# Query-times-state multiply of the linear-attention rounds moved from the vector engine to GpSimd

A Trainium2 kernel in raw Bass, reviewed for correctness before it was run.

## The reference

~~~python
import numpy as np
import jax
import jax.numpy as jnp
def _softmax(x, axis=-1):
    return jax.nn.softmax(x, axis=axis)
def _gelu(x):
    return jax.nn.gelu(x, approximate=True)
def _silu(x):
    return jax.nn.silu(x)
def _sigmoid(x):
    return jax.nn.sigmoid(x)
def _layernorm(x, axis=-1, eps=1e-05):
    m = jnp.mean(x, axis=axis, keepdims=True)
    v = jnp.var(x, axis=axis, keepdims=True)
    return (x - m) / jnp.sqrt(v + eps)
def _scatter_add(tgt, idx, src, axis=0):
    return tgt.at[idx].add(src)
def _segment_sum(src, seg, n):
    return jax.ops.segment_sum(src, seg, n)
kernel_name = 'mk_macaron_d1_jaxref_r8_c6a4de'
def setup_inputs(seed: int=0):
    np.random.seed(seed)
    _w = jnp.asarray
    def _L0_attn_setup():
        import jax, jax.numpy as jnp
        import numpy as np
        EPS = 1e-05
        NUM_HEADS = 16
        def _linear_attention(x, Wq, Wk, Wv, Wo, bo):
            B, L, E = x.shape
            H = NUM_HEADS
            D = E // H
            q = (x @ Wq.T).reshape(B, L, H, D)
            k = (x @ Wk.T).reshape(B, L, H, D)
            v = (x @ Wv.T).reshape(B, L, H, D)
            phi_q = jax.nn.elu(q) + 1.0
            phi_k = jax.nn.elu(k) + 1.0
            pq = jnp.moveaxis(phi_q, 1, 0)
            pk = jnp.moveaxis(phi_k, 1, 0)
            vt = jnp.moveaxis(v, 1, 0)
            S0 = jnp.zeros((B, H, D, D), x.dtype)
            z0 = jnp.zeros((B, H, D), x.dtype)
            def step(carry, inp):
                S, z = carry
                pq_t, pk_t, v_t = inp
                S = S + pk_t[..., :, None] * v_t[..., None, :]
                z = z + pk_t
                num = jnp.einsum('bhd,bhde->bhe', pq_t, S)
                den = jnp.sum(pq_t * z, axis=-1, keepdims=True) + EPS
                return ((S, z), num / den)
            (_, _), out = jax.lax.scan(step, (S0, z0), (pq, pk, vt))
            out = jnp.moveaxis(out, 0, 1).reshape(B, L, E)
            return out @ Wo.T + bo
        key = jax.random.key(seed)
        ks = jax.random.split(key, 6)
        B, L, E = (4, 512, 128)
        s = 1.0 / np.sqrt(E)
        return {'x': jax.random.normal(ks[0], (B, L, E), jnp.float32), 'Wq': jax.random.normal(ks[1], (E, E), jnp.float32) * s, 'Wk': jax.random.normal(ks[2], (E, E), jnp.float32) * s, 'Wv': jax.random.normal(ks[3], (E, E), jnp.float32) * s, 'Wo': jax.random.normal(ks[4], (E, E), jnp.float32) * s, 'bo': jnp.zeros((E,), jnp.float32)}
    _L0_attn_in = _L0_attn_setup()
    def _L0_ffn_setup():
        import jax, jax.numpy as jnp
        import numpy as np
        NUM_EXPERTS = 8
        HIDDEN = 128
        FFN = 512
        BATCH = 2
        SEQ = 256
        key = jax.random.key(seed)
        k_x, k_g, k_u, k_d = jax.random.split(key, 4)
        scale_in = 1.0 / np.sqrt(HIDDEN)
        scale_mid = 1.0 / np.sqrt(FFN)
        return {'hidden_states': jax.random.normal(k_x, (BATCH, SEQ, HIDDEN), dtype=jnp.float32), 'Wg': jax.random.normal(k_g, (NUM_EXPERTS, HIDDEN, FFN), dtype=jnp.float32) * scale_in, 'Wu': jax.random.normal(k_u, (NUM_EXPERTS, HIDDEN, FFN), dtype=jnp.float32) * scale_in, 'Wd': jax.random.normal(k_d, (NUM_EXPERTS, FFN, HIDDEN), dtype=jnp.float32) * scale_mid}
    _L0_ffn_in = _L0_ffn_setup()
    _d = {'L0_attn_x': _L0_attn_in['x'], 'L0_attn_Wq': _L0_attn_in['Wq'], 'L0_attn_Wk': _L0_attn_in['Wk'], 'L0_attn_Wv': _L0_attn_in['Wv'], 'L0_attn_Wo': _L0_attn_in['Wo'], 'L0_attn_bo': _L0_attn_in['bo'], 'L0_ffn_Wg': _L0_ffn_in['Wg'], 'L0_ffn_Wu': _L0_ffn_in['Wu'], 'L0_ffn_Wd': _L0_ffn_in['Wd']}
    _x0 = _d['L0_attn_x']
    _d['L0_attn_x'] = jax.random.normal(jax.random.fold_in(jax.random.key(seed), 1), (8, 1024, 128), dtype=_x0.dtype)
    del _x0
    return _d
def reference(L0_attn_x, L0_attn_Wq, L0_attn_Wk, L0_attn_Wv, L0_attn_Wo, L0_attn_bo, L0_ffn_Wg, L0_ffn_Wu, L0_ffn_Wd):
    def _L0_attn_ref(x, Wq, Wk, Wv, Wo, bo):
        import jax, jax.numpy as jnp
        import numpy as np
        EPS = 1e-05
        NUM_HEADS = 16
        def _linear_attention(x, Wq, Wk, Wv, Wo, bo):
            B, L, E = x.shape
            H = NUM_HEADS
            D = E // H
            q = (x @ Wq.T).reshape(B, L, H, D)
            k = (x @ Wk.T).reshape(B, L, H, D)
            v = (x @ Wv.T).reshape(B, L, H, D)
            phi_q = jax.nn.elu(q) + 1.0
            phi_k = jax.nn.elu(k) + 1.0
            pq = jnp.moveaxis(phi_q, 1, 0)
            pk = jnp.moveaxis(phi_k, 1, 0)
            vt = jnp.moveaxis(v, 1, 0)
            S0 = jnp.zeros((B, H, D, D), x.dtype)
            z0 = jnp.zeros((B, H, D), x.dtype)
            def step(carry, inp):
                S, z = carry
                pq_t, pk_t, v_t = inp
                S = S + pk_t[..., :, None] * v_t[..., None, :]
                z = z + pk_t
                num = jnp.einsum('bhd,bhde->bhe', pq_t, S)
                den = jnp.sum(pq_t * z, axis=-1, keepdims=True) + EPS
                return ((S, z), num / den)
            (_, _), out = jax.lax.scan(step, (S0, z0), (pq, pk, vt))
            out = jnp.moveaxis(out, 0, 1).reshape(B, L, E)
            return out @ Wo.T + bo
        return _linear_attention(x, Wq, Wk, Wv, Wo, bo)
    def _L0_ffn_ref(hidden_states, Wg, Wu, Wd):
        import jax, jax.numpy as jnp
        import numpy as np
        NUM_EXPERTS = 8
        HIDDEN = 128
        FFN = 512
        BATCH = 2
        SEQ = 256
        B, S, H = hidden_states.shape
        x = hidden_states.reshape(-1, H)
        def expert_step(acc, w):
            wg, wu, wd = w
            h = jax.nn.silu(x @ wg) * (x @ wu)
            return (acc + h @ wd, None)
        acc, _ = jax.lax.scan(expert_step, jnp.zeros_like(x), (Wg, Wu, Wd))
        return acc.reshape(B, S, H)
    x = L0_attn_x
    x = x + 0.5 * _L0_ffn_ref(_layernorm(x, axis=-1), L0_ffn_Wg, L0_ffn_Wu, L0_ffn_Wd)
    x = x + _L0_attn_ref(_layernorm(x, axis=-1), L0_attn_Wq, L0_attn_Wk, L0_attn_Wv, L0_attn_Wo, L0_attn_bo)
    x = x + 0.5 * _L0_ffn_ref(_layernorm(x, axis=-1), L0_ffn_Wg, L0_ffn_Wu, L0_ffn_Wd)
    return x
_drawn_inputs = setup_inputs
def setup_inputs(seed=0):
    import zlib
    import numpy as np
    out = dict(_drawn_inputs(seed))
    spreads = {'L0_attn_bo': (0.0, 0.1)}
    factors = {'L0_attn_Wq': 4.188}
    for name, (base, spread) in spreads.items():
        noise = np.random.default_rng([zlib.crc32(name.encode()), seed]).standard_normal(out[name].shape)
        drawn = base * np.exp(spread * noise) if base else spread * noise
        out[name] = jnp.asarray(drawn.astype(out[name].dtype))
    for name, factor in factors.items():
        out[name] = (out[name] * factor).astype(out[name].dtype)
    return out
~~~

## The kernel before

This version passed the check below.

Parts that the change does not touch are left out, as marked.

~~~python
from collections import defaultdict
from contextlib import ExitStack
import concourse.bass as bass
from concourse import mybir
P = 128
F32 = mybir.dt.float32
F16 = mybir.dt.float16
I32 = mybir.dt.int32
ALU = mybir.AluOpType
ACT = mybir.ActivationFunctionType
AX = mybir.AxisListType
LN_EPS = 1e-5
ATT_EPS = 1e-5
HEADS = 16
W_EXP = 4
MIN_EXP = 40
H_EXP = 2 * (7 + W_EXP + 1) - 15
EXP_MASK = 0x7F800000
LAG = 4
PACE = 10
ATT_STEP = 102
NORM_LEAD = 18
SPARE = 680
def macaron_program(nc, x_d, wq_d, wk_d, wv_d, wo_d, bo_d, wg_d, wu_d, wd_d, out_d):
    B, L, E = x_d.shape
    X, _, FF = wg_d.shape
    D = E // HEADS
    T = 512
    TT = T // P
    BB = L // T
    NB = B * BB
    SL = FF // P
    NC = X * SL
    NP = 4
    NU_A = NC // NP
    assert E == P and BB == 2 and FF % P == 0 and L % T == 0 and X % NP == 0
    MAXIMA = [(0, "w_scale", 1), (0, "w_max", (0, 2)), (1, "w_max", (0, 3)), (2, "w_max", (1, 1)), (3, "w_max", (1, 2)),
              (4, "w_max", (1, 3)), (4, "w_diag", 2), (5, "w_scale", 2),
              (7, "w_max", (2, 1)), (8, "w_max", (2, 2)), (9, "w_max", (2, 3)), (9, "w_diag", 3), (10, "w_scale", 3),
              (14, "h_scales", 0)]
    WARM = (22, 4, 9)
    SPREADS = [(0, 1), (7, 2), (12, 3)]
    LATE = {("d", 0): 1, ("d", 1): 5, ("g", 2): 6, ("u", 2): 6, ("g", 3): 7, ("u", 3): 8, ("d", 2): 11}
    VECTOR_LOW = {(w, x): SL * x + v for w, v in (("g", -5), ("u", -4), ("d", 1)) for x in range(4 - (w == "d"), X)}
# ... lines 45 to 49 left out
    NS = len(segs)
    NU = NS * NC
    assert B == 8 and len(seg_of) == 2 * NB
    pe_at, act_at, dve_at, pool_at, sp_at = (defaultdict(list) for _ in range(5))
    load, pair, held = defaultdict(int), {}, {}
    def room(t, n):
# ... lines 56 to 63 left out
        return share
    def vector(t, kind, i, n, two=False):
        while True:
            share = room(t, n)
            if share and not (two and any(pair.get(u) == "pool" for u in share)):
                break
            t += 1
# ... lines 71 to 76 left out
        return end + (SPARE - load[end] < 192)
    def gpsimd(t, kind, i, units):
        while any(t + k in pair for k in range(units)):
            t += 1
# ... lines 81 to 83 left out
    def take(t, kind, i, then=None):
        while t in held or t + 1 in held or (then and room(t + 1, T + 64) is None):
            t += 1
        held[t] = held[t + 1] = (kind, i)
        pe_at[t].append((kind, i))
        if then:
            vector(t + 1, then, i, T + 64)
        return t
    normed = {"": 0, "att_": 0}
    def layer_norm(t, i, of):
        t = vector(t, of + "stats", i, SPARE)
        t = vector(t, of + "aggr", i, SPARE // 2)
        pool_at[t].append((of + "rstd", i))
        t = vector(t + 2, of + "shift", i, 64)
        t = max(t, normed[of])
        for j in range(TT):
            act_at[t + j].append((of + "norm", TT * i + j))
        act_at[t + TT].append((of + "hi", i))
        t = vector(t + TT + 1, of + "lo", i, T + 64)
        sp_at[t].append((of + "T", i))
        normed[of] = t
        return t + 1
    load.update({t: -(T + 64) for t in range(NC)})
    for x in range(X):
        for w, lead in (("g", -6), ("u", -5), ("d", 0)):
            t = LATE.get((w, x), max(SL * x + lead, 0))
            if x or w == "d":
                act_at[t].append(("w" + w + "_hi", x))
                if (w, x) in VECTOR_LOW:
                    dve_at[VECTOR_LOW[w, x]].append(("w" + w + "_lo", x))
                    load[VECTOR_LOW[w, x]] += SPARE
                else:
                    pool_at[t].append(("w" + w + "_lo", x))
    for t, kind, i in MAXIMA:
# ... lines 118 to 133 left out
    for i, w in enumerate("qkvo"):
        t = take(t + 2, "watt_T", i)
        act_at[t + 1].append(("watt_copy", i))
        if w != "o":
            t = vector(t + 2, "watt_max", i, SPARE)
            t = take(t + 1, "watt_spread", i, "watt_scale")
            act_at[t + 3].append(("watt_hi", i))
            vector(t + 4, "watt_lo", i, 256)
    def att_head(b, at):
        for j, a in enumerate(blocks_of(b)):
            t = layer_norm(max(at + 8 * j, NC * (seg_of[1, a] + 1) + LAG + 4), a, "att_")
            gpsimd(t, "x_bias", a, 1)
            t = take(t + 3, "proj_k", a)
            act_at[t + 1].append(("k_evac", a))
            t = take(t + 2, "proj_q", a)
            act_at[t + 1].append(("q_evac", a))
            t = take(t + 2, "proj_v", a)
            act_at[t + 1].append(("v_evac", a))
        t += 2
        while (t - LAG + 4) % NC < 8 or any(load[t + k] or act_at[t + k] for k in range(1, 4)):
            t += 1
        act_at[t].append(("exp", b))
        load.update({t + k: SPARE for k in range(1, 4)})
        exp_at.append(t)
        t += 4
        for a in blocks_of(b):
            t = vector(t, "phi_k", a, T + 64, True)
        sp_at[t].append(("store_k", b))
        for a in blocks_of(b):
            t = vector(t, "phi_q", a, T + 64, True)
        sp_at[t].append(("store_q", b))
        begin = t
        for a in blocks_of(b):
            t = vector(t, "z_scan", a, 2 * T + 64, True)
            z = gpsimd(t, "q_z", a, 1)
        return begin, z
    def att_rounds(b, stored, t, before, rounds):
        begin = v = max(stored + 2, rounds)
        sp_at[t].append(("den_store", b))
        t = max(t + 2, before)
        sp_at[t].append(("den_load", b))
        recip = vector(vector(t + 3, "den", b, L + 64), "recip", b, 9 * P)
        sp_at[recip].append(("rden_store", b))
        sp_at[recip + 2].append(("rden_load", b))
        recip += 6
        for d in range(D):
            r = b * D + d
            v = gpsimd(max(v, begin + PACE * d), "k_v", r, 2)
            if d > 1:
                pool_at[v - 2].append(("num_add", r - 1))
            sp_at[max(v - 6, stored)].append(("k_rep", r))
            sp_at[max(v - 6, stored)].append(("q_rep", r))
            for j in range(BB):
                v = vector(v, "kv_scan", BB * r + j, 2 * T + 64, True)
            for j in range(BB):
                v = vector(v, "q_state", BB * r + j, T + 64, True)
        pool_at[v + 1].append(("num_add", r))
        u = v + 4
        t = max(u, recip)
        for a in blocks_of(b):
            t = vector(t, "att_out", a, T + 64, True)
        for a in blocks_of(b):
            t = take(t + 1, "wo", a, "att_resid")
        assert t + 2 <= NC * seg_of[2, b * BB] - NORM_LEAD
        return t, u
    exp_at, heads, ends = [], [], (0, 0)
    for b in range(B + 1):
        if b < B:
            heads.append(att_head(b, NC + LAG + 4 + ATT_STEP * b))
        if b:
            ends = att_rounds(b - 1, *heads[b - 1], *ends)
    FIRST, LAST = -1, NU + LAG + 8
    down_in = defaultdict(list)
    later = {}
    for n in range(NU):
        later[n + LAG] = n + LAG + (n % NC == 0 or n == NU_A)
    for t in exp_at:
        later.update({t - 3: t + 1, t - 2: t + 1, t - 1: t + 2, t: t + 2})
    for n in range(NU):
        down_in[max(later[n + LAG], max(down_in, default=0))].append(n)
    consumer = {"norm_T": "lo", "out_T": "resid", "proj_k": "k_evac", "proj_q": "q_evac",
                "proj_v": "v_evac", "wo": "att_resid", "watt_T": "watt_copy",
                "watt_spread": "watt_scale", "spread": "w_scale"}
    turns = [("norm_T", 0), ("spread", 0)]
    turns += [held[t] for t in sorted(held) if held.get(t - 1) != held[t]]
    turn = {use: i for i, use in enumerate(turns)}
    with ExitStack() as ctx:
        def sb(name, shape, dt=F32):
            return ctx.enter_context(nc.sbuf_tensor(name, shape, dt))
        wg_hi, wg_lo = sb("wg_hi", [P, NC * P], F16), sb("wg_lo", [P, NC * P], F16)
        wu_hi, wu_lo = sb("wu_hi", [P, NC * P], F16), sb("wu_lo", [P, NC * P], F16)
        wd_hi, wd_lo = sb("wd_hi", [P, NC * P], F16), sb("wd_lo", [P, NC * P], F16)
        x_tok = sb("x_tok", [P, NB * TT, E])
        n_raw = NC * P
        NR = 3
        names = [("k_act", L), ("k_lin", L), ("q_act", L), ("q_lin", L), ("v_T", 2 * L), ("rden", L), ("num", L),
                 ("k_rep", NR * L), ("q_rep", NR * L), ("kv", NR * L)]
        arena = sb("arena", [P, max(3 * n_raw, sum(n for _, n in names))])
        raw_g, raw_u, raw_d = (arena[:, i * n_raw:(i + 1) * n_raw] for i in range(3))
        part, at = {}, 0
        for name, n in names:
            part[name] = arena[:, at:at + n]
            at += n
        ka, kl, qa, ql = part["k_act"], part["k_lin"], part["q_act"], part["q_lin"]
        v_T, rden, num = part["v_T"], part["rden"], part["num"]
        def ring(name, i):
            return part[name][:, i % NR * L:(i % NR + 1) * L]
        NHF = 4
        def h_sb(n):
            return arena[:, 3 * n_raw + n % NHF * T:3 * n_raw + (n % NHF + 1) * T]
        silu_sb = sb("silu_sb", [P, 3, T])
        NH = 8
        h_hi, h_lo = sb("h_hi", [P, NH, T], F16), sb("h_lo", [P, NH, T], F16)
        down_sb = sb("down_sb", [P, T])
        NX = 2
# ... lines 249 to 273 left out
        G, U, DN, Q, K, V = (0, 2), (1, 3), (4, 5), 6, 7, 8
# ... lines 275 to 281 left out
        psum = [ctx.enter_context(nc.psum_tensor(f"bank{i}", [P, T], F32)) for i in range(8)]
        NG, NUP = 3, 3
        gate_ps, up_ps, down_ps, misc_ps = psum[0:3], psum[3:6], psum[6], psum[7]
        rep_d = nc.dram_tensor("rep_scratch", (B, 2, P, L), F32, kind="Internal").ap()
        term_d = nc.dram_tensor("term_scratch", (B, D, P, P), F32, kind="Internal").ap()
        rden_d = nc.dram_tensor("rden_scratch", (B, HEADS, L), F32, kind="Internal").ap()
        sems = {}
        def sem(name):
            if name not in sems:
                sems[name] = ctx.enter_context(nc.semaphore(name))
# ... lines 292 to 302 left out
        def by_vector(w, x):
            return x == 0 and w != "d" or (w, x) in VECTOR_LOW
        def low_of(w, x):
            return sem(f"w{w}_lo" if by_vector(w, x) else f"w{w}_lo_pool")
        def low_count(w, x):
            return sum(by_vector(w, y) == by_vector(w, x) for y in range(x + 1))
        SPREAD = [(0, 2), (4, 1), (2, 2), (5, 1)]
# ... lines 310 to 313 left out
        def _(sp):
# ... lines 315 to 317 left out
            def load_w(w, i):
                pair = slice(i * X // NP, (i + 1) * X // NP)
                if w < 2:
                    sp.dma_start(piece(w, i).rearrange("p (x f) -> p x f", f=FF),
                                 (wg_d, wu_d)[w][pair, :, :].rearrange("x e f -> e x f")).then_inc(sem(f"w{w}_in{i}"), 16)
                else:
                    sp.dma_start(piece(w, i).rearrange("p (c e) -> p c e", e=E),
                                 wd_d[pair, :, :].rearrange("x (j p) e -> p (x j) e", p=P)).then_inc(sem(f"w{w}_in{i}"), 16)
# ... lines 326 to 336 left out
            for n in range(FIRST, LAST):
                for kind, i in sp_at[n]:
# ... lines 339 to 358 left out
                    elif kind == "k_rep":
                        b, d = divmod(i, D)
                        sp.wait_ge(sem("store_k"), 16 * (b + 1))
                        if i >= NR:
                            sp.wait_ge(sem("k_v"), BB * (i - NR + 1))
                        src = rep_d[b, 0, :, :].rearrange("(h d) t -> h d t", d=D)[:, d:d + 1, :]
                        sp.dma_start(ring("k_rep", i), src.to_broadcast([HEADS, D, L])).then_inc(sem(f"k_rep{i % NR}"), 16)
                    elif kind == "q_rep":
                        b, d = divmod(i, D)
                        sp.wait_ge(sem("store_q"), 16 * (b + 1))
                        if i >= NR:
                            sp.wait_ge(sem("q_state"), BB * (i - NR + 1))
                        src = rep_d[b, 1, :, :].rearrange("(h d) t -> h d t", d=D)[:, d:d + 1, :]
                        sp.dma_start(ring("q_rep", i), src.to_broadcast([HEADS, D, L])).then_inc(sem(f"q_rep{i % NR}"), 16)
                    elif kind == "den_store":
                        sp.wait_ge(sem("q_z"), BB * (i + 1))
# ... lines 375 to 396 left out
        def _(pe):
# ... lines 398 to 402 left out
            def spread(i):
                pe.wait_ge(sem("w_diag"), i + 1)
                take_turn("spread", i)
                for j in range(SPREAD[i][1]):
                    made = pe.matmul(misc_ps[:, cols(j, P)], ones[:, :], max_diag[:, j, :], start=True, stop=True)
                made.then_inc(sem("spread"), 1)
            def norm_T():
# ... lines 410 to 413 left out
            def gate(n):
                s, c = divmod(n, NC)
                i, bank = s % NX, gate_ps[n % NG]
                if n == 0:
                    pe.wait_ge(sem("lo"), 1)
                elif c == 0:
                    pe.wait_ge(sem(f"xn_T{i}"), 16 * ((s - 1) // NX + 1 if i else s // NX))
                if s == 0 and c % SL == 0:
                    pe.wait_ge(low_of("g", c // SL), low_count("g", c // SL))
                if n >= NG:
                    pe.wait_ge(sem("silu"), n - NG + 1)
                pe.matmul(bank[:, :], wg_hi[:, cols(c, P)], xn_hi[:, i, :], start=True, stop=False)
                pe.matmul(bank[:, :], wg_hi[:, cols(c, P)], xn_lo[:, i, :], start=False, stop=False)
                pe.matmul(bank[:, :], wg_lo[:, cols(c, P)], xn_hi[:, i, :], start=False, stop=True).then_inc(sem("gate"), 1)
            def up(n):
                s, c = divmod(n, NC)
# ... lines 430 to 437 left out
                pe.matmul(bank[:, :], wu_hi[:, cols(c, P)], xn_lo[:, i, :], start=False, stop=False)
                pe.matmul(bank[:, :], wu_lo[:, cols(c, P)], xn_hi[:, i, :], start=False, stop=True).then_inc(sem("up"), 1)
            def down(n):
                s, c = divmod(n, NC)
                i = n % NH
                pe.wait_ge(sem("h_lo"), n - NC + 1) if n >= NC else pe.wait_ge(sem("h_lo_first"), n + 1)
                if s == 0 and c % SL == 0:
                    pe.wait_ge(low_of("d", c // SL), low_count("d", c // SL))
# ... lines 446 to 468 left out
            for n in range(FIRST, LAST):
# ... lines 470 to 478 left out
                for kind, i in pe_at[n]:
# ... lines 480 to 498 left out
                    elif kind == "wo":
# ... lines 500 to 502 left out
                        for t in range(TT):
                            made = pe.matmul(misc_ps[:, cols(t, P)], num[:, cols(i % BB * TT + t, P)], watt_t[3][:, :],
                                             start=True, stop=True)
                        made.then_inc(sem("wo"), 1)
                    elif kind == "watt_T":
                        pe.wait_ge(sem(f"watt_in{i}"), 16)
# ... lines 509 to 516 left out
        def _(act):
# ... lines 518 to 520 left out
            def weight_high(w, hi, raw, of, x):
                late = int(x >= X // NP)
                act.wait_ge(sem("w_scale"), (1, 3)[late] if w != "d" else (2, 4)[late])
                act.activation(hi[:, cols(x, FF)], raw[:, cols(x, FF)], ACT.Copy, scale=scale[of[late]]
                               ).then_inc(sem(f"w{w}_hi"), 1)
# ... lines 526 to 531 left out
            def high(n):
                act.wait_ge(sem("h"), n + 1)
                if n >= NH:
                    act.wait_ge(sem("down"), n - NH + 1)
                act.activation(h_hi[:, n % NH, :], up_ps[n % NUP][:, :] if n >= NC else h_sb(n), ACT.Copy).then_inc(sem("h_hi"), 1)
            def down_evac(e):
                act.wait_ge(sem("down"), NC * e if e else NU_A)
                if e:
                    act.wait_ge(sem("out_T"), e)
# ... lines 541 to 551 left out
            for n in range(FIRST, LAST):
# ... lines 553 to 560 left out
                for kind, i in act_at[n]:
# ... lines 562 to 573 left out
                    elif kind == "hi":
                        act.wait_ge(sem("norm"), TT * (i + 1))
                        if i >= 3:
                            act.wait_ge(sem(f"xn_T{i % NX}"), 16 * ((i - 3) // NX + 1 if i % NX else (i - 2) // NX))
                        act.activation(half_tok[:, i % 2, 0, :], xn_tok[:, 0, :], ACT.Copy).then_inc(sem("hi"), 1)
                    elif kind == "att_norm":
                        a, t = divmod(i, TT)
                        if t == 0:
                            act.wait_ge(sem("att_shift"), a + 1)
# ... lines 583 to 590 left out
                    elif kind == "k_evac":
                        b, j = divmod(i, BB)
                        act.wait_ge(sem("proj_k"), i + 1)
                        if b:
# ... lines 595 to 599 left out
                    elif kind == "q_evac":
                        b, j = divmod(i, BB)
                        act.wait_ge(sem("proj_q"), i + 1)
                        if b:
# ... lines 604 to 607 left out
                    elif kind == "v_evac":
                        b, j = divmod(i, BB)
                        act.wait_ge(sem("proj_v"), i + 1)
                        if b > 1:
# ... lines 612 to 622 left out
                    elif kind == "watt_hi":
                        act.wait_ge(sem("watt_scale"), i + 1)
                        act.activation(watt_hi[i][:, :], watt_t[i][:, :], ACT.Copy, scale=scale[Q + i]
                                       ).then_inc(sem("watt_hi"), 1)
        @block.vector
        def _(dve):
            def norm_stats(blk, k, out):
# ... lines 630 to 640 left out
            def norm_shift(k, done, value, out):
                dve.wait_ge(sem(done), value)
                dve.scalar_tensor_tensor(shift[:, k, :], mean_var[:, k, :, 0], -1.0, rstd[:, k, :], ALU.mult, ALU.mult
                                         ).then_inc(sem(out), 1)
            def piece_max(w, i, to):
                dve.wait_ge(sem(f"w{w}_in{i}"), 16)
                dve.tensor_reduce(to, piece(w, i), AX.X, ALU.max, apply_absolute_value=True).then_inc(sem("w_max"), 1)
            def diagonal(i):
                k, m = SPREAD[i]
                dve.wait_ge(sem("w_max"), (2, 3, 9, 12)[i])
                if i > 1:
                    parts = amax_part[:, 0:2, :] if m == 2 else amax_part[:, 2:3, :]
                    dve.tensor_reduce(cells(0, k, m), parts, AX.X, ALU.max).then_inc(sem("w_row"), 1)
                    dve.wait_ge(sem("w_row"), i - 1)
                if i:
                    dve.wait_ge(sem("spread"), i)
                for j in range(m):
                    made = dve.tensor_scalar(max_diag[:, j, :], ident[:, :], amax_row[k + j], None, ALU.mult)
                made.then_inc(sem("w_diag"), 1)
            def take_scale(k, m, out):
# ... lines 661 to 667 left out
                dve.wait_ge(sem("scale_step"), chain["scale"])
                dve.tensor_scalar(cells(4, k, m), cells(2, k, m), 2.0 ** -MIN_EXP, 2.0 ** -W_EXP, ALU.max, ALU.mult
                                  ).then_inc(sem("scale_step"), 1)
                chain["scale"] += 1
# ... lines 672 to 676 left out
            def group_scales(z):
                dve.wait_ge(sem("w_scale"), 1 + 2 * z)
                dve.tensor_scalar(h_first[z], scale[G[z]], 2.0 ** -H_EXP, None, ALU.mult)
                dve.tensor_scalar(gu_unscale[z], unscale[G[z]], unscale[U[z]], 0.5 * 2.0 ** H_EXP, ALU.mult, ALU.mult
                                  ).then_inc(sem("h_first"), 1)
            def group_out(z):
                dve.wait_ge(sem("w_scale"), 2 + 2 * z)
                dve.wait_ge(sem("h_first"), z + 1)
                dve.tensor_tensor(out_scale[z], gu_unscale[z], unscale[DN[z]], ALU.mult).then_inc(sem("out_scale"), 1)
            def weight_low(w, hi, lo, raw, of, x):
                dve.wait_ge(sem(f"w{w}_hi"), x + 1)
                dve.scalar_tensor_tensor(lo[:, cols(x, FF)], raw[:, cols(x, FF)], scale[of[x >= X // NP]], hi[:, cols(x, FF)],
                                         ALU.mult, ALU.subtract).then_inc(low_of(w, x), 1)
            def h(n):
                dve.wait_ge(sem("silu"), n + 1)
# ... lines 692 to 696 left out
                if NHF <= n < NC:
                    dve.wait_ge(sem("h_lo_first"), n - NHF + 1)
                dve.scalar_tensor_tensor(up_ps[n % NUP][:, :] if n >= NC else h_sb(n), silu_sb[:, n % 3, :], (h_scale if n >= NC else h_first)[group(n)],
                                         up_ps[n % NUP][:, :],
                                         ALU.mult, ALU.mult).then_inc(sem("h"), 1)
            def low(n):
                dve.wait_ge(sem("h_hi"), n + 1)
# ... lines 704 to 723 left out
            for n in range(FIRST, LAST):
# ... lines 725 to 728 left out
                for kind, i in dve_at[n]:
# ... lines 730 to 740 left out
                    elif kind == "w_scale":
                        weight_scale(i)
                        if i == 2:
                            group_scales(1)
                        else:
                            group_out(i // 2)
                    elif kind == "h_scales":
# ... lines 748 to 752 left out
                        for z in range(2):
                            made = dve.tensor_scalar(h_scale[z], out_scale[z], out_rec, h_first[z], ALU.mult, ALU.mult)
                        made.then_inc(sem("h_scales"), 1)
                    elif kind == "stats":
                        f, blk = segs[i]
                        if f == 1:
                            dve.wait_ge(sem(f"x_in{blk}"), 16)
                        else:
                            dve.wait_ge(sem("att_resid"), blk + 1)
                        norm_stats(blk, i % 2, "stats")
# ... lines 763 to 768 left out
                        dve.tensor_tensor(half_tok[:, i % 2, 1, :], xn_tok[:, 0, :], half_tok[:, i % 2, 0, :], ALU.subtract
                                          ).then_inc(sem("lo"), 1)
                    elif kind == "resid":
                        blk = segs[max(i - 1, 0)][1]
                        dve.wait_ge(sem("out_T"), i + 1)
                        dve.tensor_tensor(x_flat(blk), misc_ps[:, :], x_flat(blk), ALU.add
                                          ).then_inc(sem("resid"), 1)
                    elif kind == "att_stats":
                        dve.wait_ge(sem("resid"), seg_of[1, i] + 2)
                        norm_stats(i, 2 + i % 2, "att_stats")
                    elif kind == "att_aggr":
                        norm_aggr(2 + i % 2, "att_stats", i + 1, "att_var_eps")
                    elif kind == "att_shift":
                        norm_shift(2 + i % 2, "att_rstd", i + 1, "att_shift")
                    elif kind == "att_lo":
                        dve.wait_ge(sem("att_hi"), i + 1)
                        dve.tensor_tensor(half_tok[:, 2 + i % 2, 1, :], xn_tok[:, 1, :], half_tok[:, 2 + i % 2, 0, :],
                                          ALU.subtract).then_inc(sem("att_lo"), 1)
                    elif kind == "phi_k":
                        dve.wait_ge(sem("exp_k"), i // BB + 1)
                        j = i % BB
                        dve.scalar_tensor_tensor(ka[:, cols(j)], ka[:, cols(j)], 1.0, kl[:, cols(j)], ALU.min, ALU.add
                                                 ).then_inc(sem("phi_k"), 1)
                    elif kind == "phi_q":
                        dve.wait_ge(sem("exp_q"), i // BB + 1)
                        j = i % BB
                        dve.scalar_tensor_tensor(qa[:, cols(j)], qa[:, cols(j)], 1.0, ql[:, cols(j)], ALU.min, ALU.add
                                                 ).then_inc(sem("phi_q"), 1)
                    elif kind == "z_scan":
                        j = i % BB
                        dve.wait_ge(sem("phi_k"), i + 1)
                        if j:
                            dve.wait_ge(sem("z_scan"), i)
                        first = kl[:, j * T - 1:j * T] if j else 0.0
                        dve.tensor_tensor_scan(kl[:, cols(j)], ka[:, cols(j)], ka[:, cols(j)], first, ALU.add, ALU.bypass
                                               ).then_inc(sem("z_scan"), 1)
                    elif kind == "kv_scan":
                        r, j = divmod(i, BB)
                        buf = ring("kv", r)
                        dve.wait_ge(sem("k_v"), i + 1)
                        if j:
                            dve.wait_ge(sem("kv_scan"), i)
                        first = buf[:, j * T - 1:j * T] if j else 0.0
                        dve.tensor_tensor_scan(buf[:, cols(j)], buf[:, cols(j)], buf[:, cols(j)], first, ALU.add, ALU.bypass
                                               ).then_inc(sem("kv_scan"), 1)
                    elif kind == "q_state":
                        r, j = divmod(i, BB)
                        b, d = divmod(r, D)
                        dve.wait_ge(sem("kv_scan"), BB * (r + 1))
                        if j == 0:
                            dve.wait_ge(sem(f"q_rep{r % NR}"), 16 * (r // NR + 1))
                        if d == 0 and b:
                            dve.wait_ge(sem("wo"), BB * (b - 1) + j + 1)
                        state = ring("kv", r)[:, cols(j)]
                        dve.tensor_tensor(state if d else num[:, cols(j)], ring("q_rep", r)[:, cols(j)], state, ALU.mult
                                          ).then_inc(sem("q_state"), 1)
                    elif kind == "den":
                        dve.wait_ge(sem("den_load"), 16 * (i + 1))
                        if i:
                            dve.wait_ge(sem("rden_store"), 16 * i)
                        dve.tensor_reduce(den_all[:, :], rden.rearrange("p (d t) -> p t d", d=D), AX.X, ALU.add
                                          ).then_inc(sem("den"), 1)
                    elif kind == "recip":
                        dve.wait_ge(sem("den"), i + 1)
                        dve.tensor_scalar(den_all[:, :], den_all[:, :], ATT_EPS, None, ALU.add).then_inc(sem("den_eps"), 1)
                        dve.wait_ge(sem("den_eps"), i + 1)
                        dve.reciprocal(den_all[:, :], den_all[:, :]).then_inc(sem("recip"), 1)
                    elif kind == "att_out":
                        b, j = divmod(i, BB)
                        dve.wait_ge(sem("num_add"), added(b * D + D - 1))
                        dve.wait_ge(sem("rden_load"), 16 * (b + 1))
                        dve.tensor_tensor(num[:, cols(j)], num[:, cols(j)], rden[:, cols(j)], ALU.mult
                                          ).then_inc(sem("att_out"), 1)
                    elif kind == "att_resid":
                        dve.wait_ge(sem("wo"), i + 1)
                        dve.wait_ge(sem("x_bias"), i + 1)
                        dve.tensor_tensor(x_flat(i), misc_ps[:, :], x_flat(i), ALU.add).then_inc(sem("att_resid"), 1)
                    elif kind == "watt_max":
                        dve.wait_ge(sem("watt_copy"), i + 1)
                        dve.tensor_reduce(amax_row[Q + i], watt_t[i][:, :], AX.X, ALU.max, apply_absolute_value=True
                                          ).then_inc(sem("watt_row"), 1)
                        dve.wait_ge(sem("watt_row"), i + 1)
                        if i:
                            dve.wait_ge(sem("watt_spread"), i)
                        else:
                            dve.wait_ge(sem("spread"), 4)
                        dve.tensor_scalar(max_diag[:, 0, :], ident[:, :], amax_row[Q + i], None, ALU.mult
                                          ).then_inc(sem("watt_diag"), 1)
                    elif kind == "watt_scale":
                        dve.wait_ge(sem("watt_spread"), i + 1)
                        take_scale(Q + i, 1, "watt_scale")
                    elif kind == "watt_lo":
                        dve.wait_ge(sem("watt_hi"), i + 1)
                        dve.scalar_tensor_tensor(watt_lo[i][:, :], watt_t[i][:, :], scale[Q + i], watt_hi[i][:, :],
                                                 ALU.mult, ALU.subtract).then_inc(sem("watt_lo"), 1)
        @block.gpsimd
        def _(pool):
            def row_pow(k, done, value, out):
                pool.wait_ge(sem(done), value)
                pool.tensor_tensor(rstd[:, k, :], var_eps[:, k, :], minus_half[:, :], ALU.pow).then_inc(sem(out), 1)
            def weight_low(w, hi, lo, raw, of, x):
                pool.wait_ge(sem(f"w{w}_hi"), x + 1)
                scaled = raw[:, cols(x, FF)]
                pool.tensor_scalar(scaled, scaled, scale[of[x >= X // NP]], None, ALU.mult).then_inc(sem("w_scaled"), 1)
                chain["scaled"] += 1
                pool.wait_ge(sem("w_scaled"), chain["scaled"])
# ... lines 875 to 881 left out
            pool.memset(ident[:, :], 0.0).then_inc(sem("pool_zero"), 1)
            pool.memset(ones[:, :], 1.0)
            pool.memset(minus_half[:, :], -0.5).then_inc(sem("pool_half"), 1)
            pool.wait_ge(sem("pool_zero"), 1)
            pool.affine_select(out=ident[:, :], in_=ident[:, :], compare_op=ALU.not_equal, fill=1.0,
                               base=0, pattern=[[-1, P]], channel_multiplier=1).then_inc(sem("pool_const"), 1)
            pool.wait_ge(sem("pool_half"), 1)
            row_pow(0, "var_eps", 1, "rstd")
            for n in range(FIRST, LAST):
                if 0 <= n - 1 < NC:
                    low(n - 1)
                for kind, i in pool_at[n]:
                    if kind == "wg_lo":
                        weight_low("g", wg_hi, wg_lo, raw_g, G, i)
                    elif kind == "wu_lo":
                        weight_low("u", wu_hi, wu_lo, raw_u, U, i)
                    elif kind == "wd_lo":
                        weight_low("d", wd_hi, wd_lo, raw_d, DN, i)
                    elif kind == "rstd":
                        row_pow(i % 2, "var_eps", i + 1, "rstd")
                    elif kind == "att_rstd":
                        row_pow(2 + i % 2, "att_var_eps", i + 1, "att_rstd")
                    elif kind == "x_bias":
                        if i == 0:
                            pool.wait_ge(sem("bo_in"), 16)
                        pool.wait_ge(sem("att_norm"), TT * (i + 1))
                        bias = bo_all[:, :].rearrange("p (a e) -> p a e", a=1).to_broadcast([P, TT, E])
                        pool.tensor_tensor(x_block(i), x_block(i), bias, ALU.add).then_inc(sem("x_bias"), 1)
                    elif kind == "q_z":
                        j = i % BB
                        pool.wait_ge(sem("z_scan"), i + 1)
                        pool.wait_ge(sem("phi_q"), i + 1)
                        pool.tensor_tensor(ql[:, cols(j)], qa[:, cols(j)], kl[:, cols(j)], ALU.mult).then_inc(sem("q_z"), 1)
                    elif kind == "k_v":
                        b, d = divmod(i, D)
                        pool.wait_ge(sem(f"k_rep{i % NR}"), 16 * (i // NR + 1))
                        pool.wait_ge(sem("v_evac"), BB * (b + 1))
                        if i >= NR:
                            pool.wait_ge(sem("q_state"), BB * (i - NR + 1))
                            if (i - NR) % D:
                                pool.wait_ge(sem("num_add"), added(i - NR))
                        for j in range(BB):
                            pool.tensor_tensor(ring("kv", i)[:, cols(j)], ring("k_rep", i)[:, cols(j)],
                                               v_T[:, cols(b % 2 * BB + j)],
                                               ALU.mult).then_inc(sem("k_v"), 1)
                    elif kind == "num_add":
                        if i % D > 1:
                            pool.wait_ge(sem("num_add"), added(i - 1))
                        pool.wait_ge(sem("q_state"), BB * (i + 1))
                        pool.dma_start(num, ring("kv", i), accum_op=ALU.add).then_inc(sem("num_add"), 16)
_INS = ['L0_attn_x', 'L0_attn_Wq', 'L0_attn_Wk', 'L0_attn_Wv', 'L0_attn_Wo', 'L0_attn_bo',
        'L0_ffn_Wg', 'L0_ffn_Wu', 'L0_ffn_Wd']
def kernel(**inputs):
    import numpy as _np
    import concourse.bacc as _bacc
    from concourse import mybir as _mybir
    from concourse.bass_utils import run_bass_kernel_spmd as _run
    nc = _bacc.Bacc("TRN2", target_bir_lowering=False, num_devices=1)
    arrays, args = {}, []
    for name in _INS:
        a = _np.ascontiguousarray(inputs[name])
        arrays[f"in_{name}"] = a
        args.append(nc.dram_tensor(f"in_{name}", a.shape, _mybir.dt.from_np(a.dtype), kind="ExternalInput").ap())
    shape = inputs['L0_attn_x'].shape
    out = nc.dram_tensor("out_0", shape, _mybir.dt.float32, kind="ExternalOutput").ap()
    macaron_program(nc, *args, out)
    r = _run(nc, [arrays], core_ids=[0])
    return r.results[0]["out_0"]
~~~

## The change

The change takes load off the vector engine during the attention rounds. The elementwise product of the replicated queries with the scanned key-value state is issued by GpSimd, next to the key-value product it already makes, and takes a two-unit GpSimd slot in the schedule. Each half of the product follows the scan of its own half of the sequence, so GpSimd can begin on the first half early. The query-replica wait and the wait that protects `num` from the previous batch's output projection move along with it.

~~~diff
--- before.py
+++ after.py
@@ -184,10 +184,9 @@
             sp_at[max(v - 6, stored)].append(("k_rep", r))
             sp_at[max(v - 6, stored)].append(("q_rep", r))
             for j in range(BB):
                 v = vector(v, "kv_scan", BB * r + j, 2 * T + 64, True)
-            for j in range(BB):
-                v = vector(v, "q_state", BB * r + j, T + 64, True)
+            v = gpsimd(v, "q_state", r, 2)
         pool_at[v + 1].append(("num_add", r))
         u = v + 4
         t = max(u, recip)
         for a in blocks_of(b):
@@ -810,19 +809,8 @@
                             dve.wait_ge(sem("kv_scan"), i)
                         first = buf[:, j * T - 1:j * T] if j else 0.0
                         dve.tensor_tensor_scan(buf[:, cols(j)], buf[:, cols(j)], buf[:, cols(j)], first, ALU.add, ALU.bypass
                                                ).then_inc(sem("kv_scan"), 1)
-                    elif kind == "q_state":
-                        r, j = divmod(i, BB)
-                        b, d = divmod(r, D)
-                        dve.wait_ge(sem("kv_scan"), BB * (r + 1))
-                        if j == 0:
-                            dve.wait_ge(sem(f"q_rep{r % NR}"), 16 * (r // NR + 1))
-                        if d == 0 and b:
-                            dve.wait_ge(sem("wo"), BB * (b - 1) + j + 1)
-                        state = ring("kv", r)[:, cols(j)]
-                        dve.tensor_tensor(state if d else num[:, cols(j)], ring("q_rep", r)[:, cols(j)], state, ALU.mult
-                                          ).then_inc(sem("q_state"), 1)
                     elif kind == "den":
                         dve.wait_ge(sem("den_load"), 16 * (i + 1))
                         if i:
                             dve.wait_ge(sem("rden_store"), 16 * i)
@@ -923,8 +911,18 @@
                         for j in range(BB):
                             pool.tensor_tensor(ring("kv", i)[:, cols(j)], ring("k_rep", i)[:, cols(j)],
                                                v_T[:, cols(b % 2 * BB + j)],
                                                ALU.mult).then_inc(sem("k_v"), 1)
+                    elif kind == "q_state":
+                        b, d = divmod(i, D)
+                        pool.wait_ge(sem(f"q_rep{i % NR}"), 16 * (i // NR + 1))
+                        if d == 0 and b:
+                            pool.wait_ge(sem("wo"), BB * b)
+                        for j in range(BB):
+                            pool.wait_ge(sem("kv_scan"), BB * i + j + 1)
+                            state = ring("kv", i)[:, cols(j)]
+                            pool.tensor_tensor(state if d else num[:, cols(j)], ring("q_rep", i)[:, cols(j)], state, ALU.mult
+                                               ).then_inc(sem("q_state"), 1)
                     elif kind == "num_add":
                         if i % D > 1:
                             pool.wait_ge(sem("num_add"), added(i - 1))
                         pool.wait_ge(sem("q_state"), BB * (i + 1))
~~~

## The check

The check is the build for the chip, then a run in the instruction-level simulator with its race detector on. The run must end, and the outputs must be finite and agree with the reference within bounds. The ways it can end:

A. it passes
B. a data race: two accesses to the same memory (SBUF, PSUM or DRAM) that nothing orders, a PSUM bank conflict among them
C. a semaphore race: a wait that different increments can meet, or an increment or clear that is not ordered with a wait and can change what the wait sees
D. deadlock or hang: instructions wait on each other for ever, whether the build finds the cycle, the simulator stops, or the run times out
E. NaN or inf turns up in an output or on the way
F. wrong values: finite, but they differ from the reference by more than the check allows
G. a read of memory that was never written or still holds another tile's data, or an access out of bounds
H. the build refuses the kernel: no space, an operand or instruction that the hardware rules do not allow, or a check of the builder such as low-precision accumulation
I. the chip stops the program with an error

## The review, before the run

**kv ring, scan against multiply (riskiest).** Before the change, both `q_state` halves ran on the vector engine, in order behind both scans, and also waited for `kv_scan >= BB * (r + 1)`. Now GpSimd waits per half: `pool.wait_ge(sem("kv_scan"), BB * i + j + 1)`.

The two halves are not independent. The second scan seeds itself from the first half: `first = buf[:, j * T - 1:j * T] if j else 0.0`. With j = 1 and T = 512 it reads column 511 of `ring("kv", r)`. For d > 0 the multiply works in place (`state if d else num[:, cols(j)]`), so its j = 0 half writes columns 0 to 511 of that same buffer, column 511 included.

Take r = 1, d = 1:
- The scans are numbered 2 and 3 and raise `kv_scan` to 3 and then 4.
- Scan 3 on the vector engine waits with `dve.wait_ge(sem("kv_scan"), i)`, which is `>= 3`.
- `q_state` j = 0 on GpSimd waits for `2 * 1 + 0 + 1 = 3`.

One increment releases both instructions. One reads column 511 and the other overwrites it, on different engines.

Could another wait order them?
- The `q_rep` wait concerns a DMA.
- The `wo` wait applies only at d = 0.
- The preceding GpSimd work of the round is `k_v`, which does not wait for scan 3.
- The `gpsimd(v, "q_state", r, 2)` slot lies after the second scan in the planned timetable. That fixes program order on GpSimd and orders nothing against the vector engine.
- An unrelated wait, such as one for a layer norm, might happen to cover a few rounds. It cannot cover all 56 rounds with d > 0.

If GpSimd wins, the second half is seeded with q·S instead of S, so the values can also go wrong. At d = 0 the output goes to `num`, so round 0 is clean.

**q_state halves and num_add.** `q_state` rises by 2 per round, now from GpSimd in order. `num_add` waits for `BB * (i + 1)` before its accumulating DMA reads the ring, so both halves have landed. `num_add` for r-1 is appended at the step of `k_v` r, behind `q_state` r-1 in program order. Safe.

**Ring reuse.** `k_v` for i ≥ 3 waits for `q_state >= BB * (i - NR + 1)` and, where an add exists, for `num_add`. The j = 1 multiply waited for scan 1, so both old scans are finished. Safe.

**q_rep ring.** SP reloads only after `q_state >= BB * (i - NR + 1)`. The multiply waits for the slot's own semaphore at `16 * (i // NR + 1)`. Safe.

**num across batches.** At d = 0 both halves wait for `wo >= BB * b`, which is all of the previous batch's projections. That is at least as strict as the old per-half wait. `num_add` for d = 1 waits for the d = 0 write through `q_state`. Safe.

**Deadlock.** GpSimd now blocks on `kv_scan`, whose inputs come from `k_v` earlier in its own stream. The reciprocal row power and bias work that the vector engine needs is planned at earlier steps. The `wo` wait falls near where it stood before, and rounds begin no earlier than `u` of the preceding batch. No cycle is visible.

**Semaphores.** `kv_scan` is raised only by the vector engine and `q_state` only by GpSimd. Both are monotonic and never cleared.

**Build.** All operands are fp32 in SBUF, in the form `k_v` already uses. GpSimd touches no PSUM here, which the Trainium skill's PSUM page forbids. Two GpSimd units replace two vector slots, so the assertion on `NORM_LEAD` should hold, although its margin cannot be seen.

**Numerics.** Same product, same dtype. No new unwritten read.

Least trustworthy place: the per-half `kv_scan` wait in front of an in-place write to the column that seeds the next scan. A full wait for `BB * (i + 1)` before the j = 0 multiply would close it.

Chances: A 5%, B 86%, C 1%, D 3%, E 0.5%, F 3%, G 0.5%, H 1%, I 0%.

Forecast: B

## The result

The version failed with a data race.

~~~text
RaceCondition: Single-core race (core 0)
WRITE(arena) without proper synchronization with prior op READ(arena) which is DVE instruction #393, but this WRITE is only synchronized with DVE instructions through #390.
Prior Instruction I-21655 : DVE TensorScalarPtr wait:S[kv_scan]>=3 out=[dt.float32@arena_set+15872:[[17408, 128], [1, 512]]] in=[dt.float32@arena_set+15872:[[17408, 128], [1, 512]], dt.float32@arena_set+15871:[[17408, 128], [1, 1]], dt.float32@arena_set+15872:[[17408, 128], [1, 512]]] op0=AluOpType.add reverse0=False op1=AluOpType.bypass reverse1=False apply_transpose=False is_tensor_scalar_addr=False is_scalar_tensor_tensor=True is_tensor_tensor_scan=True negate_second_output=False  update:S[kv_scan]++1
Current Instruction I-27581 :  PL TensorTensor wait:S[kv_scan]>=3 out=[dt.float32@arena_set+15360:[[17408, 128], [1, 512]]] in=[dt.float32@arena_set+12288:[[17408, 128], [1, 512]], dt.float32@arena_set+15360:[[17408, 128], [1, 512]]] op=AluOpType.mult  update:S[q_state]++1
~~~

## The repair

A later version passed the same check. Against the failing version:

~~~diff
--- before.py
+++ after.py
@@ -911,20 +911,20 @@
                         for j in range(BB):
                             pool.tensor_tensor(ring("kv", i)[:, cols(j)], ring("k_rep", i)[:, cols(j)],
                                                v_T[:, cols(b % 2 * BB + j)],
                                                ALU.mult).then_inc(sem("k_v"), 1)
                     elif kind == "q_state":
                         b, d = divmod(i, D)
                         pool.wait_ge(sem(f"q_rep{i % NR}"), 16 * (i // NR + 1))
                         if d == 0 and b:
                             pool.wait_ge(sem("wo"), BB * b)
+                        pool.wait_ge(sem("kv_scan"), BB * (i + 1))
                         for j in range(BB):
-                            pool.wait_ge(sem("kv_scan"), BB * i + j + 1)
                             state = ring("kv", i)[:, cols(j)]
                             pool.tensor_tensor(state if d else num[:, cols(j)], ring("q_rep", i)[:, cols(j)], state, ALU.mult
                                                ).then_inc(sem("q_state"), 1)
                     elif kind == "num_add":
                         if i % D > 1:
                             pool.wait_ge(sem("num_add"), added(i - 1))
                         pool.wait_ge(sem("q_state"), BB * (i + 1))
                         pool.dma_start(num, ring("kv", i), accum_op=ALU.add).then_inc(sem("num_add"), 16)
 _INS = ['L0_attn_x', 'L0_attn_Wq', 'L0_attn_Wk', 'L0_attn_Wv', 'L0_attn_Wo', 'L0_attn_bo',
~~~

## Why

The fault is the per-half wait that the change put before the multiply on GpSimd: `pool.wait_ge(sem("kv_scan"), BB * i + j + 1)`. It treats the two halves of a round as independent. The second scan, however, takes its start value from the first half: `first = buf[:, j * T - 1:j * T] if j else 0.0`. For d > 0 the multiply overwrites that half in place, through `state if d else num[:, cols(j)]`.

The offsets in the tool message fit the layout of `arena`. With L = 1024 the parts before the kv ring are:
- `k_act`, `k_lin`, `q_act`, `q_lin`: 4 × 1024, up to 4096;
- `v_T`: 2048, up to 6144;
- `rden` and `num`: up to 8192;
- `k_rep`: 3 × 1024, up to 11264;
- `q_rep`: 3 × 1024, up to 14336;
- the kv ring: up to 17408, which is the row length in the message.

Slot 1 of the kv ring therefore covers 15360 to 16383, and slot 1 of `q_rep` starts at 12288.

The prior instruction writes 512 elements from 15872, which is column 512 of kv slot 1, and reads one element at 15871, which is column 511. It waits for `kv_scan` >= 3. With `dve.wait_ge(sem("kv_scan"), i)` that is scan 3, so r = 1 and j = 1.

The current instruction writes 512 elements from 15360 and reads 12288. It also waits for `kv_scan` >= 3. With `BB * i + j + 1` that is i = 1, j = 0, the first round with d = 1. The only element the two share is 15871, the seed.

Scan 2, the first half of round 1, raises `kv_scan` to 3. That one increment releases both scan 3 on the vector engine and the in-place multiply on GpSimd. Nothing orders the read of column 511 against its overwriting. The detector reports that the write is ordered only through DVE instruction #390, while the read is #393.

Round 0 does not race this way, because at d = 0 the product goes to `num`. Before the change, the multiply stood behind both scans on the vector engine and waited for `BB * (r + 1)`.

The repair is a single move of the wait. `pool.wait_ge(sem("kv_scan"), BB * (i + 1))` now stands before the loop, and the per-half wait is gone. For round 1 the value is 4, and only scan 3's own completion takes the semaphore from 3 to 4. The read of the seed has then finished before either half is multiplied. This is a real ordering of the two accesses, so it cures the fault and does not merely silence the detector. At d = 0 the full wait is stricter than the seed hazard needs, but does no harm.

The `q_rep` wait, the `wo` wait and the two-unit `gpsimd` slot are left as they were, and the repaired version passed. They have nothing to do with this race. The planned slot is sought from the step that the second scan's placement returns, but it fixes only the order within GpSimd's own stream.

The message reports one conflict. By the code the same pair of waits recurs in every round with d > 0, which is 56 of 64. Whether the detector would object to each of them was not run. The evidence also does not show whether any value came out wrong, or which two vector instructions lie between #390 and #393.

## On a chip

The hazard is real on a chip: the Trainium skill's overview says engines run in parallel and that unsynchronised access to the same memory is a genuine hazard. If GpSimd overwrites column 511 first, the second half of the scan starts from the product instead of the state, and the output is finite but wrong, with nothing in the kernel to report it. How often GpSimd would win is not shown by any run.

## The review in hindsight

The review named the cause and the letter. The deciding step was to ask what else reads the half that the multiply overwrites. That led to `first = buf[:, j * T - 1:j * T] if j else 0.0`, a read across the half boundary.

It then put one round into numbers. For r = 1 both `dve.wait_ge(sem("kv_scan"), i)` and GpSimd's wait come to 3, which is what the tool printed for both instructions. It also saw that d = 0 is clean, in keeping with the report falling on round 1.

It did not accept the planned timetable as an ordering between engines, and it searched the other GpSimd waits for one that would cover scan 3. The full wait it proposed is the line the repair uses.

## What to carry to other kernels

When an instruction moves to another engine, list every read and write that program order or a wait on the old engine kept apart, and find a semaphore for each. If a wait is split per chunk and the work is in place, check whether a later chunk of the producer still reads the earlier chunk, as a scan seeded from its neighbour does. Two instructions on different engines that wait for the same value of one semaphore are not ordered with each other by it. A slot in a planned timetable does not order engines either.
